# A change to a kernel

A Trainium2 kernel in raw Bass. Each change is traced through the code before it is run; then its result is given, and at the end why.

## The inputs

From the reference program:

~~~python
kernel_name = 'mk_gnn_preln_d2_gnn_r8_4cc603'
~~~

The reference program's inputs, by name, type and shape:

~~~text
x: float32 [6250, 64]
src: int32 [206250]
dst: int32 [206250]
edge_attr_16: float32 [206250, 16]
edge_weight: float32 [206250]
L0_gnn_ew1: float32 [145, 128]
L0_gnn_eb1: float32 [128]
L0_gnn_ew2: float32 [128, 128]
L0_gnn_eb2: float32 [128]
L0_gnn_nw1: float32 [192, 128]
L0_gnn_nb1: float32 [128]
L0_gnn_nw2: float32 [128, 64]
L0_gnn_nb2: float32 [64]
L1_gnn_W1: float32 [64, 128]
L1_gnn_a_src1: float32 [1, 4, 32]
L1_gnn_a_dst1: float32 [1, 4, 32]
L1_gnn_b1: float32 [128]
L1_gnn_W2: float32 [128, 64]
L1_gnn_a_src2: float32 [1, 1, 64]
L1_gnn_a_dst2: float32 [1, 1, 64]
L1_gnn_b2: float32 [64]
~~~

## The kernel

This version passes the check below. Parts that the changes do not touch are left out, as marked.

~~~python
import concourse.bass as bass
from concourse import mybir
from contextlib import ExitStack, contextmanager
F32 = mybir.dt.float32
BF16 = mybir.dt.bfloat16
I32 = mybir.dt.int32
ALU = mybir.AluOpType
ACT = mybir.ActivationFunctionType
AX = mybir.AxisListType
P = 128
N_NODES, N_EDGES = 6250, 206250
F_IN, F_HID, F_EDGE, CUTOFF = 64, 128, 16, 5.0
HEADS, CH, OUT_DIM, SLOPE = 4, 32, 64, 0.2
NT = -(-N_NODES // P)
# ... lines 15 to 17 left out
U = 4
GE = P * U
GE_BITS = 9
GROUPS = (N_EDGES + NT * (GE - 1)) // GE + 1
ROW_GROUPS = GROUPS + 2
BATCH = 26
REC = F_EDGE + 4
KX = F_IN + REC
# ... lines 26 to 31 stand in the diff
def part_words(heads):
    return -(-3 * heads // 2)
def row_words(heads, ch):
    return part_words(heads) + heads * (ch + 1)
class Group:
    def __init__(self, i, off, before):
        self.i, self.off, self.before = i, off, before
        self.at = off if i is None else i + off
    def slot(self, n):
        return self.off % n
    def done(self, per=1):
# ... lines 43 to 70 stand in the diff
    def __call__(self, ins):
        self.count += 1
        ins.then_inc(self.sem, 1)
        self.eng.wait_ge(self.sem, self.shift + self.count)
# ... lines 75 to 82 left out
def gnn_kernel(nc, x, src, dst, dst_next, attr, ew, ew1, eb1, ew2, eb2, nw1, nb1, nw2, nb2,
               W1, a_src1, a_dst1, b1, W2, a_src2, a_dst2, b2, out):
    ctx = ExitStack()
    with ctx:
# ... lines 87 to 97 left out
        tables = [dram(f"table{n}", [NT * P, row_words(*layer)]) for n, layer in enumerate(LAYERS)]
# ... lines 99 to 109 left out
        ident_b = sb("ident_b", [P, P], BF16)
        neg_ident = sb("neg_ident", [P, P], BF16)
        lanes = sb("lanes", [P, P])
        lanes_b = sb("lanes_b", [P, P], BF16)
# ... lines 114 to 136 left out
        first_node = sb("first_node", [P, ROW_GROUPS])
# ... lines 138 to 155 left out
        def carve(start, shape, dt=F32):
            words = 1
            for n in shape:
                words *= n
            words = words if dt != BF16 else words // 2
            v = arena[:, start:start + words]
            assert start + words <= ARENA, (start, shape)
            if dt != F32:
                v = v.bitcast(dt)
            names = " ".join("abcd"[:len(shape)])
            kw = {"abcd"[n]: shape[n] for n in range(len(shape))}
            return v.rearrange(f"p ({names}) -> p {names}", **kw), start + words
        at = 0
        src_i, at = carve(at, [COLS], I32)
        dst_i, at = carve(at, [COLS], I32)
        weight, at = carve(at, [COLS])
        bucket, at = carve(at, [COLS])
        lane_s, at = carve(at, [COLS])
        edge_d, at = carve(at, [COLS, 2])
        pos_s, at = carve(at, [COLS], I32)
        pos_d, at = carve(at, [COLS], I32)
        pos_f, at = carve(at, [COLS])
        hit, at = carve(at, [COLS])
        rank, at = carve(at, [COLS])
        dst_c, at = carve(at, [COLS], I32)
# ... lines 181 to 191 left out
        at = 0
        own_parts, at = carve(at, [NT, 3, F_HID], BF16)
        xg, at = carve(at, [4, U, KX])
        hot, at = carve(at, [4, U, P], BF16)
        hot_f, at = carve(at, [4, U, P])
        hot_t, at = carve(at, [2, GE], BF16)
        x_t, at = carve(at, [2, GE])
        mid_e, at = carve(at, [2, GE])
# ... lines 200 to 222 stand in the diff
        def S(name):
            if name not in s:
                s[name] = sem(name)
            return s[name]
        agg = acc[:, 0:NT * F_HID].rearrange("p (t f) -> p t f", f=F_HID)
        block = ctx.enter_context(nc.Block())
        def bucket_reg(eng, order, g):
            return eng.value_load(bucket_of[order][0:1, bass.ds(g.at, 1)], min_val=0, max_val=NT - 1)
        @block.sync
        def _(sp):
            sp.dma_start(src_i, src.rearrange("(p j) -> p j", p=P)).then_inc(S("src_in"), 16)
            sp.dma_start(dst_i, dst.rearrange("(p j) -> p j", p=P)).then_inc(S("dst_in"), 16)
            sp.dma_start(pos_d, dst_next.rearrange("(p j) -> p j", p=P)).then_inc(S("next_in"), 16)
            sp.dma_start(weight, ew.rearrange("(p j) -> p j", p=P)).then_inc(S("weight_in"), 16)
            sp.dma_start(xs, x.rearrange("(t p) f -> p t f", p=P)).then_inc(S("x_in"), 16)
# ... lines 238 to 275 left out
            sp.wait_ge(S("sorted_s"), 1)
            sp.wait_ge(S("arena_free"), 1)
            rs = rec_s.rearrange("(g p u) w -> g p u w", p=P, u=U)
            def load_records(of):
# ... lines 280 to 282 left out
                if g.back(4).exists():
                    sp.wait_ge(S("x_transposed"), g.back(4).done())
                    sp.wait_ge(S("lane_ready"), g.back(4).done())
# ... lines 286 to 288 left out
            for n, (heads, ch) in enumerate(LAYERS):
                row = row_words(heads, ch)
                sp.wait_ge(S("table_ready"), n + 1)
                sp.dma_start(tables[n].rearrange("(t p) f -> p t f", p=P),
                             tab[:, 0:NT * row].rearrange("p (t f) -> p t f", f=row)).then_inc(S("table_out"), 16)
                if n == 0:
                    sp.wait_ge(S("sorted_d"), 1)
                def load_ids(of):
                    g = of(0)
# ... lines 298 to 312 stand in the diff
        @block.gpsimd
        def _(pool):
            pool.memset(ident, 0.0).then_inc(S("const0"), 1)
            pool.memset(lower, 1.0).then_inc(S("const0"), 1)
# ... lines 317 to 402 left out
            def gather_h(of):
# ... lines 404 to 406 left out
                pool.wait_ge(S(f"rec_in{g.slot(4)}"), g.uses(4, 16))
                pool.sem_inc(S("pool_go"), 1)
# ... lines 409 to 416 left out
            for n, (heads, ch) in enumerate(LAYERS):
                row = row_words(heads, ch)
                node_in = hs if n == 0 else acc[:, 0:NT * F_HID].rearrange("p (t f) -> p t f", t=NT)
                tile_inputs("gat_in", n + 1, "gat_x", [(node_in, F_HID if n else F_IN)], "gat_t", n * NT)
                pool.wait_ge(S("table_out"), 16 * (n + 1))
                def gather_rows(of):
# ... lines 423 to 439 stand in the diff
            act.wait_ge(S("pos_ready_s"), 1)
            act.wait_ge(S("weight_in"), 16)
            def stage(i):
                for k in range(2):
                    cols = bass.ds((2 * i + k) * BATCH, BATCH)
# ... lines 445 to 447 left out
                    act.activation(rec[:, :, F_EDGE], weight[:, cols], ACT.Copy, scale=1.0 / CUTOFF).then_inc(S("staging"), 1)
                    act.activation(rec[:, :, F_EDGE + 1], lane_s[:, cols], ACT.Copy).then_inc(S("staging"), 1)
                    act.activation(rec[:, :, F_EDGE + 2].bitcast(I32), dst_c[:, cols], ACT.Copy).then_inc(S("staging"), 1)
                    act.activation(where[k], pos_s[:, cols], ACT.Copy).then_inc(S("staging"), 1)
                    act.wait_ge(S(f"attr_in{k}"), 16 * i + 16)
                    act.activation(rec[:, :, 0:F_EDGE], attr_in[k], ACT.Copy).then_inc(S("attr_used"), 1)
                    act.wait_ge(S("attr_used"), 2 * i + k + 3)
                    act.wait_ge(S("staging"), 8 * i + 4 * (k + 1))
                    act.sem_inc(S("staged_s"), 1)
# ... lines 457 to 493 left out
            def node_mlp(of):
                g = of(0)
                if g is not None:
# ... lines 497 to 499 left out
                    act.activation(tile_t[0:F_IN, g.slot(2), 0, :], ps[g.slot(2)][0:F_IN, 0:P], ACT.Copy).then_inc(S("node_tt"), 1)
                    act.activation(tile_t[:, g.slot(2), 1, :], ps[g.slot(2)][:, P:2 * P], ACT.Copy).then_inc(S("node_tt"), 1)
                g = of(1)
                if g is not None:
# ... lines 504 to 506 left out
                    act.activation(mid_t[:, g.slot(2), :], ps[2 + g.slot(2)][:, 0:P], ACT.Silu, bias=nb1_col).then_inc(S("node_act"), 1)
# ... lines 508 to 510 left out
            for n, (heads, ch) in enumerate(LAYERS):
                width = heads * ch
                k_in = F_IN if n == 0 else F_HID
                def gat_tiles(of):
                    g = of(0)
                    if g is not None:
                        act.wait_ge(S("gat_t"), g.done())
                        if g.back(2).exists():
                            act.wait_ge(S("gat_mm"), g.back(2).done())
# ... lines 520 to 556 stand in the diff
            for k in range(2):
                pe.wait_ge(S("counts_ready"), k + 1)
                pe.matmul(ps[7][:, 0:NB], lower, counts, start=True, stop=True)
                pe.matmul(ps[7][:, 256:256 + NB], ones, counts, start=True, stop=True).then_inc(S("prefix_ready"), 1)
# ... lines 561 to 564 left out
            def own_tiles(of):
# ... lines 566 to 572 left out
                if g is not None:
# ... lines 574 to 576 left out
                    pe.matmul(ps[2 + g.slot(2)][:, 0:F_HID], tile_t[0:F_IN, g.slot(2), 0, :], w_own, start=True, stop=True).then_inc(S("own_done"), 1)
# ... lines 578 to 580 left out
            def edge_mlp(of):
                g = of(0)
                if g is not None:
# ... lines 584 to 587 left out
                    for u in range(U):
                        mm = pe.transpose(ps[0][0:KX, u * P:(u + 1) * P], xg[:, g.slot(4), u, :], ident)
# ... lines 590 to 593 left out
                    for u in range(U):
                        mm = pe.transpose(ps[1][:, 0:GE // 2].bitcast(BF16)[:, u * P:(u + 1) * P], hot[:, g.slot(4), u, :], ident_b)
                    mm.then_inc(S("hot_transposed"), 1)
                g = of(1)
                if g is not None:
# ... lines 599 to 605 left out
                    for part in range(3):
                        mm = pe.matmul(ps[2 + r][:, :], own_parts[:, bass.ds(b, 1), part, :].rearrange("p a f -> p (a f)"), hot_t[:, r, :],
# ... lines 608 to 610 left out
                if g is not None:
# ... lines 612 to 618 left out
                    mm = pe.matmul(ps[4 + r][:, :].rearrange("p (u f) -> p u f", u=U), ones3,
                                   b_rows.unsqueeze(1).broadcast_to([3, U, F_HID]), start=False, stop=True,
                                   skip_group_check=True)
                    mm.then_inc(S("hidden2"), 1)
                g = of(3)
                if g is not None:
# ... lines 625 to 629 left out
                    for u in range(U):
                        mm = pe.matmul(ps[6 + r][:, 0:F_HID], hot_f[:, g.slot(4), u, :], msg[:, r, u, :],
# ... lines 632 to 660 left out
            for n, (heads, ch) in enumerate(LAYERS):
                row, width = row_words(heads, ch), heads * ch
                k_in = F_IN if n == 0 else F_HID
                def gat_tiles(of):
# ... lines 665 to 671 left out
                    if g is not None:
# ... lines 673 to 675 left out
                        pe.matmul(ps[2 + g.slot(2)][:, 0:width], tile_t[0:k_in, g.slot(2), 0, :], gat_w[n], start=True, stop=True).then_inc(S("gat_mm"), 1)
                pipelined(pe, NT, 1, gat_tiles, n * NT)
                rows_t = 3 * heads
                halves = 2 if heads > 1 else 1
# ... lines 680 to 709 stand in the diff
                                    pe.wait_ge(S(f"half_max{half}"), g.back(1).done())
# ... lines 711 to 721 stand in the diff
                                                   skip_group_check=True)
                                else:
# ... lines 724 to 755 stand in the diff
            link(dve.memset(zero, 0.0))
            link(dve.memset(w_edge, 0.0))
            dve.sem_inc(S("zero_ready"), 1)
            dve.wait_ge(S("const1"), 4)
            link(dve.tensor_copy(ident_b, ident))
# ... lines 761 to 763 left out
            for order, (name, key, lane, pos) in enumerate((("s", src_i, lane_s, pos_s), ("d", dst_i, None, pos_d))):
# ... lines 765 to 772 left out
                else:
# ... lines 774 to 776 left out
                    dve.sem_inc(S("falls_ready"), 1)
# ... lines 778 to 867 left out
            def edge_mlp(of):
# ... lines 869 to 884 left out
                if g is not None:
# ... lines 886 to 889 left out
                    to = agg[:, bass.ds(b, 1), :].rearrange("p a f -> p (a f)")
# ... lines 891 to 905 left out
            for n, (heads, ch) in enumerate(LAYERS):
                row, width = row_words(heads, ch), heads * ch
                tb = tab[:, 0:NT * row].rearrange("p (t f) -> p t f", f=row)
                at_s, at_f = part_words(heads), part_words(heads) + heads
                tb_parts = tab[:, 0:NT * row].bitcast(BF16).rearrange("p (t f) -> p t f", t=NT)[
                    :, :, 0:3 * heads].rearrange("p t (k h) -> p t k h", k=3)
                ac = acc[:, 0:NT * (width + heads)].rearrange("p (t h c) -> p t h c", t=NT, h=heads)
                plain = acc[:, 0:NT * width].rearrange("p (t f) -> p t f", t=NT)
                a_s = alpha_s[:, 0:NT * heads].rearrange("p (t h) -> p t h", h=heads)
                a_d = alpha_d[:, 0:NT * heads].rearrange("p (t h) -> p t h", h=heads)
                sh = shift[:, 0:NT * heads].rearrange("p (t h) -> p t h", h=heads)
                rs = rest[:, 0:NT * heads].rearrange("p (t h) -> p t h", h=heads)
                dp = dst_parts[:, 0:NT * 3 * heads].rearrange("p (t k h) -> p t k h", t=NT, k=3)
                def gat_tiles(of):
                    g = of(1)
                    if g is not None:
                        dve.wait_ge(S("gat_mm"), g.done())
                        dve.tensor_copy(tb[:, g.at, at_f:row], ps[2 + g.slot(2)][:, 0:width]).then_inc(S("gat_copied"), 1)
# ... lines 924 to 931 left out
                for value, to in ((a_s, tb_parts), (a_d, dp)):
                    link(dve.tensor_copy(rs, value))
                    for part in range(3):
                        link(dve.tensor_copy(to[:, :, part, :], rs))
                        if part < 2:
                            link(dve.tensor_tensor(rs, rs, to[:, :, part, :], ALU.subtract))
                link(dve.tensor_tensor(sh, a_s, a_d, ALU.add))
                link(dve.scalar_tensor_tensor(sh, sh, SLOPE, sh, ALU.mult, ALU.max))
                for h in range(heads):
                    link(dve.tensor_copy(ac[:, :, h, 0:ch], tb[:, :, at_f + h * ch:at_f + (h + 1) * ch]))
# ... lines 942 to 1051 stand in the diff
                res = tab[:, 0:NT * width].rearrange("p (t f) -> p t f", t=NT)
                for h in range(heads):
                    link(dve.tensor_tensor(res[:, :, h * ch:(h + 1) * ch], ac[:, :, h, 0:ch],
                                           rs[:, :, h:h + 1].broadcast_to([P, NT, ch]), ALU.mult))
                link(dve.tensor_tensor(res, res, gat_b[n].unsqueeze(1).broadcast_to([P, NT, width]), ALU.add))
                if n == 0:
                    link(dve.tensor_scalar(plain, res, 0.0, None, ALU.max))
                    dve.sem_inc(S("gat_in"), 1)
                else:
                    link(dve.tensor_tensor(hs, xs, res, ALU.add))
                    dve.sem_inc(S("out_ready"), 1)
# ... lines 1063 to 1090 left out
~~~

## The check

Each version is built for the chip and then run in the instruction-level simulator with its race detector on. The run must end, and the outputs must be finite and agree with the reference within bounds. A version can fail by a data race, a semaphore race, a deadlock, NaN or inf, wrong values, a read of memory that it has not written, or a refusal by the build. The simulator fills memory that was never written with NaN and refuses most reads of bytes that still belong to an earlier tile. The race detector takes semaphore waits and drains, with what follows from them, as order. Queue order serves between TensorE's matmuls and transposes, except in the row-tile case below; on another engine it does not order a compute instruction's write after an earlier compute instruction's read, whatever the distance. It also counts as data races, when nothing orders them, two engines on one PSUM bank and 32-partition quadrant, reads included; two matmuls from different row tiles of one tiling mode into one bank and quadrant; and two Pool instructions in which different Q7 cores both read or both write the same 16 partitions, the cores being counted from each operand's start partition. A wait on an engine's compute instruction covers its earlier compute instructions. Most reads of SBUF or PSUM bytes last written under another tensor's name are refused, padding included.

## Change 1, to the kernel above

~~~diff
--- before.py
+++ after.py
@@ -26,6 +26,8 @@
 BIG = float(2 ** 100)
 PEEL = 8
 UNROLL = 4
+SLOTS = 8
+MAX_STEPS, LOGIT_STEPS = 11, 4
 N_WEIGHTS = 19
 LAYERS = ((HEADS, CH), (1, OUT_DIM))
 LINEAR = COLS * P
@@ -43,28 +45,31 @@
         n = per * (self.before + self.off + 1)
         return n if self.i is None else self.i * per + n
     def uses(self, slots, per):
-        n = per * ((self.before + self.off) // slots + 1)
+        earlier = (self.before - self.slot(slots) + slots - 1) // slots
+        n = per * (earlier + self.off // slots + 1)
         return n if self.i is None else self.i * (per // slots) + n
     def back(self, n):
         return Group(self.i, self.off - n, self.before)
     def exists(self):
         return self.i is not None or self.off >= 0
-def pipelined(eng, items, depth, step, before=0):
+def pipelined(eng, items, depth, step, before=0, peel=PEEL, unroll=UNROLL):
     def lookup(i, t):
         def group_of(stage):
             if i is None and not 0 <= t - stage < items:
                 return None
             return Group(i, t - stage, before)
         return group_of
-    for t in range(PEEL):
+    for t in range(peel):
         step(lookup(None, t))
-    rounds = (items - PEEL) // UNROLL
+    rounds = (items - peel) // unroll
     with eng.Fori(0, rounds) as turn:
-        i = turn * UNROLL + PEEL
-        for k in range(UNROLL):
+        i = turn * unroll + peel
+        for k in range(unroll):
             step(lookup(i, k))
-    for t in range(PEEL + rounds * UNROLL, items + depth):
+    for t in range(peel + rounds * unroll, items + depth):
         step(lookup(None, t))
+def attention_pipeline(eng, depth, step, layer):
+    pipelined(eng, GROUPS, depth, step, layer * GROUPS, peel=2 * SLOTS, unroll=SLOTS)
 class Chain:
     def __init__(self, eng, sem):
         self.eng, self.sem, self.count, self.shift = eng, sem, 0, 0
@@ -200,23 +205,22 @@
         msg, at = carve(at, [2, U, F_HID])
         lane_e, at = carve(at, [2, U], BF16)
         at = 0
-        a_hot, at = carve(at, [4, U, P], BF16)
+        a_hot, at = carve(at, [SLOTS, U, P], BF16)
         a_hot_f, at = carve(at, [4, U, P])
-        a_hot_t, at = carve(at, [4, GE], BF16)
+        turned, at = carve(at, [SLOTS, 2, GE], BF16)
         miss, at = carve(at, [4, U, P], BF16)
-        ids, at = carve(at, [4, U, 2])
+        ids, at = carve(at, [SLOTS, U, 2])
         a_lane, at = carve(at, [4, U], BF16)
-        logits_t, at = carve(at, [2, GE], BF16)
         logit, at = carve(at, [4, U * HEADS])
         logit2, at = carve(at, [4, U * HEADS])
         part_max, at = carve(at, [4, 2 * HEADS])
         new_max, at = carve(at, [4, HEADS])
         new_shift, at = carve(at, [4, HEADS])
-        shrink, at = carve(at, [4, HEADS])
+        shrink, at = carve(at, [SLOTS, HEADS])
         left, at = carve(at, [4, HEADS])
         look, at = carve(at, [4, 3 * 2 * HEADS], BF16)
-        g_rows, at = carve(at, [6, U * row_words(*LAYERS[0])])
-        g_msg, at = carve(at, [2, U * (F_HID + HEADS)])
+        g_rows, at = carve(at, [SLOTS, U * row_words(*LAYERS[0])])
+        g_msg, at = carve(at, [4, U * (F_HID + HEADS)])
         ps_all = ctx.enter_context(nc.psum_tensor("ps_all", [P, 8 * 512], F32))[:, :]
         ps = [ps_all[:, 512 * n:512 * (n + 1)] for n in range(8)]
         s = {}
@@ -298,15 +302,16 @@
                     if g is None:
                         return
                     first = sp.value_load(first_edge[0:1, bass.ds(g.at, 1)], min_val=0, max_val=LINEAR)
-                    if g.back(4).exists():
-                        sp.wait_ge(S("a_lane_ready"), g.back(4).done())
+                    r = g.slot(SLOTS)
+                    if g.back(SLOTS).exists():
+                        sp.wait_ge(S("a_lane_ready"), g.back(SLOTS).done())
                         sp.sem_inc(S("sp_go"), 1)
-                        sp.wait_ge(S(f"gathered_{g.slot(4)}"), g.back(4).uses(4, 16 * U))
+                        sp.wait_ge(S(f"gathered_{r}"), g.back(SLOTS).uses(SLOTS, 16 * U))
                         sp.sem_inc(S("sp_go"), 1)
-                    sp.dma_start(ids[:, g.slot(4), :, :].rearrange("p u w -> p (u w)"),
+                    sp.dma_start(ids[:, r, :, :].rearrange("p u w -> p (u w)"),
                                  rec_d[bass.ds(first, GE), :].rearrange("(p u) w -> p (u w)", u=U)
-                                 ).then_inc(S(f"ids_in_{g.slot(4)}"), 16)
-                pipelined(sp, GROUPS, 0, load_ids, n * GROUPS)
+                                 ).then_inc(S(f"ids_in_{r}"), 16)
+                attention_pipeline(sp, 0, load_ids, n)
             sp.wait_ge(S("out_ready"), 1)
             sp.dma_start(out.rearrange("(t p) f -> p t f", p=P), hs).then_inc(S("out_done"), 16)
             sp.wait_ge(S("out_done"), 16)
@@ -423,17 +428,18 @@
                     g = of(0)
                     if g is None:
                         return
-                    if g.back(4).exists():
-                        pool.wait_ge(S("msg_ready"), g.back(4).done())
-                        pool.wait_ge(S("logits_transposed"), g.back(4).done())
-                    pool.wait_ge(S(f"ids_in_{g.slot(4)}"), g.uses(4, 16))
+                    r = g.slot(SLOTS)
+                    if g.back(SLOTS).exists():
+                        pool.wait_ge(S("msg_ready"), g.back(SLOTS).done())
+                        pool.wait_ge(S("turned"), g.back(SLOTS).done())
+                    pool.wait_ge(S(f"ids_in_{r}"), g.uses(SLOTS, 16))
                     pool.sem_inc(S("pool_go"), 1)
                     for u in range(U):
                         pool.indirect_dma_start(
-                            g_rows[:, g.slot(4), u * row:(u + 1) * row], None, tables[n],
-                            bass.IndirectOffsetOnAxis(ap=ids[:, g.slot(4), u, 1:2].bitcast(I32), axis=0)
-                        ).then_inc(S(f"gathered_{g.slot(4)}"), 16)
-                pipelined(pool, GROUPS, 0, gather_rows, n * GROUPS)
+                            g_rows[:, r, u * row:(u + 1) * row], None, tables[n],
+                            bass.IndirectOffsetOnAxis(ap=ids[:, r, u, 1:2].bitcast(I32), axis=0)
+                        ).then_inc(S(f"gathered_{r}"), 16)
+                attention_pipeline(pool, 0, gather_rows, n)
         @block.scalar
         def _(act):
             act.sem_inc(S("attr_used"), 2)
@@ -520,37 +526,36 @@
                         act.activation(tile_t[0:k_in, g.slot(2), 0, :], ps[g.slot(2)][0:k_in, 0:P], ACT.Copy).then_inc(S("gat_tt"), 1)
                 pipelined(act, NT, 0, gat_tiles, n * NT)
                 def attend(of):
-                    g = of(0)
+                    g = of(5)
                     if g is not None:
-                        r = g.slot(4)
+                        act.wait_ge(S("max_step"), g.done(MAX_STEPS))
+                        if g.back(SLOTS).exists():
+                            act.wait_ge(S("a_shrunk"), g.back(SLOTS).done())
+                        act.activation(shrink[:, g.slot(SLOTS), 0:heads], left[:, g.slot(4), 0:heads], ACT.Exp
+                                       ).then_inc(S("shrink_ready"), 1)
+                    g = of(1)
+                    if g is not None:
                         act.wait_ge(S("a_hot_ready"), g.done())
                         if g.back(4).exists():
                             act.wait_ge(S("shown"), g.back(4).done())
+                        act.activation(miss[:, g.slot(4)], a_hot[:, g.slot(SLOTS)], ACT.Copy, scale=-1.0, bias=1.0
+                                       ).then_inc(S("miss_ready"), 1)
+                        act.wait_ge(S("turned"), g.done())
+                        if g.back(SLOTS).exists():
+                            act.wait_ge(S("looked_up"), g.back(SLOTS).done())
+                            act.wait_ge(S("shown"), g.back(SLOTS).done())
+                        act.activation(turned[:, g.slot(SLOTS)].rearrange("p k e -> p (k e)"),
+                                       ps[(4, 7)[g.slot(2)]].bitcast(BF16), ACT.Copy).then_inc(S("turned_copied"), 1)
+                    g = of(6)
+                    if g is not None:
+                        if g.back(4).exists():
                             act.wait_ge(S("a_summed"), g.back(4).done())
-                        act.activation(miss[:, r], a_hot[:, r], ACT.Copy, scale=-1.0, bias=1.0).then_inc(S("miss_ready"), 1)
-                        act.activation(a_hot_f[:, r], a_hot[:, r], ACT.Copy).then_inc(S("a_hot_f_ready"), 1)
-                        act.wait_ge(S("a_hot_transposed"), g.done())
-                        if g.back(4).exists():
-                            act.wait_ge(S("looked_up"), g.back(4).done())
-                        act.activation(a_hot_t[:, r, :], ps[4][:, 0:GE // 2].bitcast(BF16), ACT.Copy).then_inc(S("a_hot_t_ready"), 1)
-                    g = of(1)
-                    if g is not None:
-                        rows = 3 * heads
-                        act.wait_ge(S("logits_transposed"), g.done())
-                        if g.back(2).exists():
-                            act.wait_ge(S("shown"), g.back(2).done())
-                        act.activation(logits_t[0:rows, g.slot(2), :], ps[7][0:rows, 0:GE // 2].bitcast(BF16), ACT.Copy
-                                       ).then_inc(S("logits_t_ready"), 1)
-                    g = of(3)
-                    if g is not None:
-                        r = g.slot(4)
-                        act.wait_ge(S("logit_ready"), g.done())
-                        if g.back(2).exists():
-                            act.wait_ge(S("a_summed"), g.back(2).done())
-                        m = g_msg[:, g.slot(2), 0:U * (width + heads)].rearrange("p (u h c) -> p u h c", u=U, h=heads)
-                        act.activation(m[:, :, :, ch], logit[:, r, 0:U * heads].rearrange("p (u h) -> p u h", u=U), ACT.Exp).then_inc(S("exp_ready"), 1)
-                        act.activation(shrink[:, r, 0:heads], left[:, r, 0:heads], ACT.Exp).then_inc(S("shrink_ready"), 1)
-                pipelined(act, GROUPS, 3, attend, n * GROUPS)
+                        act.activation(a_hot_f[:, g.slot(4)], a_hot[:, g.slot(SLOTS)], ACT.Copy).then_inc(S("a_hot_f_ready"), 1)
+                        act.wait_ge(S("logit_step"), g.done(LOGIT_STEPS))
+                        m = g_msg[:, g.slot(4), 0:U * (width + heads)].rearrange("p (u h c) -> p u h c", u=U, h=heads)
+                        act.activation(m[:, :, :, ch], logit[:, g.slot(4), 0:U * heads].rearrange("p (u h) -> p u h", u=U), ACT.Exp
+                                       ).then_inc(S("exp_ready"), 1)
+                attention_pipeline(act, 6, attend, n)
         @block.tensor
         def _(pe):
             pe.wait_ge(S("const1"), 4)
@@ -680,30 +685,46 @@
                 pe.wait_ge(S("table_ready"), n + 1)
                 pe.wait_ge(S("picks_ready"), 6)
                 def attend(of):
-                    g = of(0)
-                    if g is not None:
-                        pe.wait_ge(S("a_hot_ready"), g.done())
-                        if g.back(1).exists():
-                            pe.wait_ge(S("a_hot_t_ready"), g.back(1).done())
-                        for u in range(U):
-                            mm = pe.transpose(ps[4][:, 0:GE // 2].bitcast(BF16)[:, u * P:(u + 1) * P], a_hot[:, g.slot(4), u, :], ident_b)
-                        mm.then_inc(S("a_hot_transposed"), 1)
                     g = of(1)
                     if g is not None:
-                        r = g.slot(4)
-                        pe.wait_ge(S(f"gathered_{r}"), g.uses(4, 16 * U))
+                        r = g.slot(SLOTS)
+                        bank = ps[(4, 7)[g.slot(2)]].bitcast(BF16)
+                        if g.back(2).exists():
+                            pe.wait_ge(S("turned_copied"), g.back(2).done())
+                        pe.wait_ge(S("a_hot_ready"), g.done())
+                        for u in range(U):
+                            pe.transpose(bank[:, u * P:(u + 1) * P], a_hot[:, r, u, :], ident_b)
+                        pe.wait_ge(S(f"gathered_{r}"), g.uses(SLOTS, 16 * U))
+                        for u in range(U):
+                            mm = pe.transpose(bank[:, GE + u * P:GE + (u + 1) * P],
+                                              g_rows[:, r, u * row:u * row + P // 2].bitcast(BF16), ident_b)
+                        mm.then_inc(S("turned"), 1)
+                    g = of(5)
+                    if g is not None:
+                        pe.wait_ge(S("max_step"), g.done(MAX_STEPS))
                         if g.back(1).exists():
-                            pe.wait_ge(S("logits_t_ready"), g.back(1).done())
+                            pe.wait_ge(S("logit_step"), g.back(1).done(LOGIT_STEPS))
+                        lk = look[:, g.slot(4), 0:6 * heads].rearrange("p (k w) -> p k w", k=3)
                         for u in range(U):
-                            mm = pe.transpose(ps[7][:, 0:GE // 2].bitcast(BF16)[:, u * P:(u + 1) * P],
-                                              g_rows[:, r, u * row:u * row + P // 2].bitcast(BF16), ident_b)
-                        mm.then_inc(S("logits_transposed"), 1)
+                            for part in range(3):
+                                mm = pe.matmul(ps[5][:, u * 2 * heads:(u + 1) * 2 * heads], turned[:, g.slot(SLOTS), 0, u * P:(u + 1) * P],
+                                               lk[:, part, :], start=(part == 0), stop=(part == 2))
+                        mm.then_inc(S("looked_up"), 1)
+                    g = of(7)
+                    if g is not None:
+                        out_w = width + heads
+                        pe.wait_ge(S("a_hot_f_ready"), g.done())
+                        pe.wait_ge(S("msg_ready"), g.done())
+                        if g.back(1).exists():
+                            pe.wait_ge(S("a_added"), g.back(1).done())
+                        for u in range(U):
+                            mm = pe.matmul(ps[6][:, 0:out_w], a_hot_f[:, g.slot(4), u, :], g_msg[:, g.slot(4), u * out_w:(u + 1) * out_w],
+                                           start=(u == 0), stop=(u == U - 1))
+                        mm.then_inc(S("a_summed"), 1)
                     g = of(2)
                     if g is not None:
-                        r = g.slot(2)
-                        b = bucket_reg(pe, 1, g)
                         pe.wait_ge(S("miss_ready"), g.done())
-                        pe.wait_ge(S("logits_t_ready"), g.done())
+                        pe.wait_ge(S("turned_copied"), g.done())
                         for half in range(halves):
                             if halves == 2:
                                 if g.back(1).exists():
@@ -711,11 +732,12 @@
                             elif g.back(2).exists():
                                 pe.wait_ge(S("half_max0"), g.back(2).done())
                             for u in range(half * (U // halves), (half + 1) * (U // halves)):
-                                bank = ps[u] if halves == 2 else ps[r]
+                                bank = ps[u] if halves == 2 else ps[g.slot(2)]
                                 at = 0 if halves == 2 else u * P
                                 for h in range(heads):
                                     pe.matmul(bank[:, at + h * P:at + (h + 1) * P], picks[n][:, h, :],
-                                              logits_t[0:rows_t, r, u * P:(u + 1) * P], start=(at + h == 0), stop=False, skip_group_check=True)
+                                              turned[0:rows_t, g.slot(SLOTS), 1, u * P:(u + 1) * P],
+                                              start=(at + h == 0), stop=False, skip_group_check=True)
                                 if halves == 2:
                                     mm = pe.matmul(bank.rearrange("p (h e) -> p h e", h=heads), miss[:, g.slot(4), u, :],
                                                    neg_ident.unsqueeze(1).broadcast_to([P, heads, P]), start=False, stop=True,
@@ -724,32 +746,7 @@
                                     mm = pe.matmul(bank[:, at:at + P], miss[:, g.slot(4), u, :], neg_ident,
                                                    start=False, stop=(u == U - 1), skip_group_check=True)
                             mm.then_inc(S("shown" if half == halves - 1 else "shown_half"), 1)
-                    g = of(3)
-                    if g is not None:
-                        r = g.slot(4)
-                        pe.wait_ge(S("look_ready"), g.done())
-                        pe.wait_ge(S("a_hot_t_ready"), g.done())
-                        if g.back(1).exists():
-                            pe.wait_ge(S("logit_ready"), g.back(1).done())
-                        lk = look[:, r, 0:6 * heads].rearrange("p (k w) -> p k w", k=3)
-                        for u in range(U):
-                            for part in range(3):
-                                mm = pe.matmul(ps[5][:, u * 2 * heads:(u + 1) * 2 * heads], a_hot_t[:, r, u * P:(u + 1) * P],
-                                               lk[:, part, :], start=(part == 0), stop=(part == 2))
-                        mm.then_inc(S("looked_up"), 1)
-                    g = of(4)
-                    if g is not None:
-                        r = g.slot(2)
-                        out_w = width + heads
-                        pe.wait_ge(S("a_hot_f_ready"), g.done())
-                        pe.wait_ge(S("msg_ready"), g.done())
-                        if g.back(1).exists():
-                            pe.wait_ge(S("a_added"), g.back(1).done())
-                        for u in range(U):
-                            mm = pe.matmul(ps[6][:, 0:out_w], a_hot_f[:, g.slot(4), u, :], g_msg[:, r, u * out_w:(u + 1) * out_w],
-                                           start=(u == 0), stop=(u == U - 1))
-                        mm.then_inc(S("a_summed"), 1)
-                pipelined(pe, GROUPS, 4, attend, n * GROUPS)
+                attention_pipeline(pe, 7, attend, n)
         @block.vector
         def _(dve):
             link = Chain(dve, S("dve_step"))
@@ -942,110 +939,137 @@
                 link(dve.memset(ac[:, :, :, ch:ch + 1], 1.0))
                 dve.sem_inc(S("table_ready"), 1)
                 halves = 2 if heads > 1 else 1
+                def one_hots(g):
+                    if g is None:
+                        return
+                    r = g.slot(SLOTS)
+                    dve.wait_ge(S(f"ids_in_{r}"), g.uses(SLOTS, 16))
+                    dve.tensor_scalar(a_lane[:, g.slot(4), :], ids[:, r, :, 0], first_node[:, bass.ds(g.at, 1)], None, ALU.subtract
+                                      ).then_inc(S("a_lane_ready"), 1)
+                    yield
+                    if g.back(SLOTS).exists():
+                        dve.wait_ge(S("turned"), g.back(SLOTS).done())
+                        dve.wait_ge(S("a_hot_f_ready"), g.back(SLOTS).done())
+                        dve.wait_ge(S("miss_ready"), g.back(SLOTS).done())
+                    dve.wait_ge(S("a_lane_ready"), g.done())
+                    dve.tensor_tensor(a_hot[:, r], lanes_b.unsqueeze(1).broadcast_to([P, U, P]),
+                                      a_lane[:, g.slot(4), :].unsqueeze(2).broadcast_to([P, U, P]), ALU.is_equal
+                                      ).then_inc(S("a_hot_ready"), 1)
+                def largest_shares(g):
+                    if g is None:
+                        return
+                    halves = 2 if heads > 1 else 1
+                    pm = part_max[:, g.slot(4), 0:halves * heads].rearrange("p (k h) -> p k h", k=halves)
+                    if halves == 1:
+                        dve.wait_ge(S("shown"), g.done())
+                        dve.tensor_reduce(pm[:, 0, :], ps[g.slot(2)], op=ALU.max, axis=AX.X).then_inc(S("half_max0"), 1)
+                        return
+                    for half, name in enumerate(("shown_half", "shown")):
+                        shown = ps_all[:, half * 1024:(half + 1) * 1024].rearrange("p (u h e) -> p h u e", u=2, h=heads)
+                        dve.wait_ge(S(name), g.done())
+                        dve.tensor_reduce(pm[:, half, :], shown, op=ALU.max, axis=AX.XY).then_inc(S(f"half_max{half}"), 1)
+                        yield
+                def new_shifts(g):
+                    if g is None:
+                        return
+                    step = S("max_step")
+                    def after(k):
+                        dve.wait_ge(step, g.back(1).done(MAX_STEPS) + k)
+                    b = bucket_reg(dve, 1, g)
+                    here = sh[:, bass.ds(b, 1), :].rearrange("p a h -> p (a h)")
+                    dst_share = a_d[:, bass.ds(b, 1), :].rearrange("p a h -> p (a h)")
+                    parts_here = dp[:, bass.ds(b, 1), :, :].rearrange("p a k h -> p (a k) h")
+                    r = g.slot(4)
+                    lk = look[:, r, 0:6 * heads].rearrange("p (k w) -> p k w", k=3)
+                    pm = part_max[:, r, 0:halves * heads].rearrange("p (k h) -> p k h", k=halves)
+                    nm, ns = new_max[:, r, 0:heads], new_shift[:, r, 0:heads]
+                    lf = left[:, r, 0:heads]
+                    if g.back(4).exists():
+                        dve.wait_ge(S("looked_up"), g.back(4).done())
+                        dve.wait_ge(S("shrink_ready"), g.back(4).done())
+                    dve.tensor_scalar(lk[:, :, 0:heads], parts_here, 1.0, None, ALU.mult).then_inc(step, 1)
+                    dve.wait_ge(S(f"half_max{halves - 1}"), g.done())
+                    dve.tensor_tensor(nm, pm[:, 0, :], pm[:, halves - 1, :], ALU.max).then_inc(step, 1)
+                    yield
+                    after(2)
+                    dve.tensor_tensor(nm, nm, dst_share, ALU.add).then_inc(step, 1)
+                    yield
+                    after(3)
+                    dve.scalar_tensor_tensor(nm, nm, SLOPE, nm, ALU.mult, ALU.max).then_inc(step, 1)
+                    yield
+                    after(4)
+                    dve.tensor_tensor(ns, nm, here, ALU.max).then_inc(step, 1)
+                    yield
+                    after(5)
+                    dve.tensor_tensor(lf, here, ns, ALU.subtract).then_inc(step, 1)
+                    dve.tensor_copy(lk[:, 0, heads:], ns).then_inc(step, 1)
+                    yield
+                    after(7)
+                    dve.tensor_scalar(here, ns, 1.0, None, ALU.mult).then_inc(step, 1)
+                    dve.tensor_tensor(nm, ns, lk[:, 0, heads:], ALU.subtract).then_inc(step, 1)
+                    yield
+                    after(9)
+                    dve.tensor_copy(lk[:, 1, heads:], nm).then_inc(step, 1)
+                    yield
+                    after(10)
+                    dve.tensor_tensor(lk[:, 2, heads:], nm, lk[:, 1, heads:], ALU.subtract).then_inc(step, 1)
+                def logits(g):
+                    if g is None:
+                        return
+                    step = S("logit_step")
+                    def after(k):
+                        dve.wait_ge(step, g.back(1).done(LOGIT_STEPS) + k)
+                    r = g.slot(4)
+                    rows = g_rows[:, g.slot(SLOTS), 0:U * row].rearrange("p (u w) -> p u w", u=U)
+                    found = ps[5][:, 0:U * 2 * heads].rearrange("p (u w) -> p u w", u=U)
+                    lg = logit[:, r, 0:U * heads].rearrange("p (u h) -> p u h", u=U)
+                    l2 = logit2[:, r, 0:U * heads].rearrange("p (u h) -> p u h", u=U)
+                    dve.wait_ge(S("looked_up"), g.done())
+                    dve.tensor_tensor(l2, rows[:, :, at_s:at_f], found[:, :, 0:heads], ALU.add).then_inc(step, 1)
+                    yield
+                    if g.back(4).exists():
+                        dve.wait_ge(S("exp_ready"), g.back(4).done())
+                    after(1)
+                    dve.scalar_tensor_tensor(lg, l2, SLOPE, l2, ALU.mult, ALU.max).then_inc(step, 1)
+                    yield
+                    after(2)
+                    dve.tensor_tensor(l2, lg, found[:, :, heads:], ALU.subtract).then_inc(step, 1)
+                    yield
+                    after(3)
+                    dve.tensor_scalar(lg, l2, 0.0, None, ALU.min).then_inc(step, 1)
+                def messages(g):
+                    if g is None:
+                        return
+                    rows = g_rows[:, g.slot(SLOTS), 0:U * row].rearrange("p (u w) -> p u w", u=U)
+                    m = g_msg[:, g.slot(4), 0:U * (width + heads)].rearrange("p (u h c) -> p u h c", u=U, h=heads)
+                    dve.wait_ge(S("exp_ready"), g.done())
+                    dve.tensor_tensor(m[:, :, :, 0:ch], rows[:, :, at_f:row].rearrange("p u (h c) -> p u h c", h=heads),
+                                      m[:, :, :, ch:ch + 1].broadcast_to([P, U, heads, ch]), ALU.mult).then_inc(S("msg_ready"), 1)
+                def sums(g):
+                    if g is None:
+                        return
+                    b = bucket_reg(dve, 1, g)
+                    to = ac[:, bass.ds(b, 1), :, :].rearrange("p a h c -> p (a h) c")
+                    if g.back(1).exists():
+                        dve.wait_ge(S("a_added"), g.back(1).done())
+                    dve.wait_ge(S("shrink_ready"), g.done())
+                    dve.tensor_tensor(to, to, shrink[:, g.slot(SLOTS), 0:heads].unsqueeze(2).broadcast_to([P, heads, ch + 1]), ALU.mult
+                                      ).then_inc(S("a_shrunk"), 1)
+                    yield
+                    dve.wait_ge(S("a_summed"), g.done())
+                    dve.wait_ge(S("a_shrunk"), g.done())
+                    dve.tensor_tensor(to, to, ps[6][:, 0:width + heads].rearrange("p (h c) -> p h c", h=heads), ALU.add
+                                      ).then_inc(S("a_added"), 1)
                 def attend(of):
-                    now, maxed, looked, summed = of(0), of(2), of(3), of(4)
-                    if now is not None:
-                        g, r = now, now.slot(4)
-                        dve.wait_ge(S(f"ids_in_{r}"), g.uses(4, 16))
-                        dve.tensor_scalar(a_lane[:, r, :], ids[:, r, :, 0], first_node[:, bass.ds(g.at, 1)], None, ALU.subtract
-                                          ).then_inc(S("a_lane_ready"), 1)
-                        if g.back(4).exists():
-                            dve.wait_ge(S("a_hot_transposed"), g.back(4).done())
-                            dve.wait_ge(S("miss_ready"), g.back(4).done())
-                            dve.wait_ge(S("a_hot_f_ready"), g.back(4).done())
-                        dve.wait_ge(S("a_lane_ready"), g.done())
-                        dve.tensor_tensor(a_hot[:, r], lanes_b.unsqueeze(1).broadcast_to([P, U, P]),
-                                          a_lane[:, r, :].unsqueeze(2).broadcast_to([P, U, P]), ALU.is_equal).then_inc(S("a_hot_ready"), 1)
-                    chain_a, chain_b = [], []
-                    if maxed is not None:
-                        g, r = maxed, maxed.slot(4)
-                        b = bucket_reg(dve, 1, g)
-                        here = sh[:, bass.ds(b, 1), :].rearrange("p a h -> p (a h)")
-                        dst_share = a_d[:, bass.ds(b, 1), :].rearrange("p a h -> p (a h)")
-                        parts_here = dp[:, bass.ds(b, 1), :, :].rearrange("p a k h -> p (a k) h")
-                        lk = look[:, r, 0:6 * heads].rearrange("p (k w) -> p k w", k=3)
-                        pm = part_max[:, r, 0:halves * heads].rearrange("p (k h) -> p k h", k=halves)
-                        nm, ns = new_max[:, r, 0:heads], new_shift[:, r, 0:heads]
-                        lf = left[:, r, 0:heads]
-                        if g.back(4).exists():
-                            dve.wait_ge(S("looked_up"), g.back(4).done())
-                            dve.wait_ge(S("shrink_ready"), g.back(4).done())
-                        dve.tensor_scalar(lk[:, :, 0:heads], parts_here, 1.0, None, ALU.mult).then_inc(S("dst_parts_in"), 1)
-                        for half in range(halves):
-                            dve.wait_ge(S("shown" if half == halves - 1 else "shown_half"), g.done())
-                            if halves == 2:
-                                shown = ps_all[:, half * 1024:(half + 1) * 1024].rearrange("p (u h e) -> p h u e", u=2, h=heads)
-                                dve.tensor_reduce(pm[:, half, :], shown, op=ALU.max, axis=AX.XY).then_inc(S(f"half_max{half}"), 1)
-                            else:
-                                dve.tensor_reduce(pm[:, half, :], ps[g.slot(2)], op=ALU.max, axis=AX.X).then_inc(S(f"half_max{half}"), 1)
-                        step = S("max_step")
-                        chain_a = [
-                            lambda: dve.tensor_tensor(nm, pm[:, 0, :], pm[:, halves - 1, :], ALU.max),
-                            lambda: dve.tensor_tensor(nm, nm, dst_share, ALU.add),
-                            lambda: dve.scalar_tensor_tensor(nm, nm, SLOPE, nm, ALU.mult, ALU.max),
-                            lambda: dve.tensor_tensor(ns, nm, here, ALU.max),
-                            lambda: dve.tensor_tensor(lf, here, ns, ALU.subtract),
-                            lambda: dve.tensor_scalar(here, ns, 1.0, None, ALU.mult),
-                            lambda: dve.tensor_copy(lk[:, 0, heads:], ns),
-                            lambda: dve.tensor_tensor(nm, ns, lk[:, 0, heads:], ALU.subtract),
-                            lambda: dve.tensor_copy(lk[:, 1, heads:], nm),
-                            lambda: dve.tensor_tensor(lk[:, 2, heads:], nm, lk[:, 1, heads:], ALU.subtract),
-                        ]
-                        steps_a = len(chain_a)
-                    if looked is not None:
-                        g2, r2 = looked, looked.slot(4)
-                        rows = g_rows[:, r2, 0:U * row].rearrange("p (u w) -> p u w", u=U)
-                        lk2 = ps[5][:, 0:U * 2 * heads].rearrange("p (u w) -> p u w", u=U)
-                        lg = logit[:, r2, 0:U * heads].rearrange("p (u h) -> p u h", u=U)
-                        l2 = logit2[:, r2, 0:U * heads].rearrange("p (u h) -> p u h", u=U)
-                        if g2.back(4).exists():
-                            dve.wait_ge(S("exp_ready"), g2.back(4).done())
-                        dve.wait_ge(S("looked_up"), g2.done())
-                        chain_b = [
-                            lambda: dve.tensor_tensor(l2, rows[:, :, at_s:at_f], lk2[:, :, 0:heads], ALU.add),
-                            lambda: dve.scalar_tensor_tensor(lg, l2, SLOPE, l2, ALU.mult, ALU.max),
-                            lambda: dve.tensor_tensor(l2, lg, lk2[:, :, heads:], ALU.subtract),
-                            lambda: dve.tensor_scalar(lg, l2, 0.0, None, ALU.min),
-                        ]
-                    for k in range(max(len(chain_a), len(chain_b))):
-                        if k < len(chain_a):
-                            if k == 0:
-                                dve.wait_ge(S(f"half_max{halves - 1}"), maxed.done())
-                            else:
-                                dve.wait_ge(S("max_step"), maxed.back(1).done(steps_a) + k)
-                            ins = chain_a[k]()
-                            ins.then_inc(S("max_step"), 1)
-                        if k < len(chain_b):
-                            if k > 0:
-                                dve.wait_ge(S("logit_step"), looked.back(1).done(4) + k)
-                            ins = chain_b[k]()
-                            ins.then_inc(S("logit_step"), 1)
-                            if k == len(chain_b) - 1:
-                                dve.wait_ge(S("logit_step"), looked.done(4))
-                                dve.sem_inc(S("logit_ready"), 1)
-                    if maxed is not None:
-                        dve.wait_ge(S("max_step"), maxed.done(steps_a))
-                        dve.wait_ge(S("dst_parts_in"), maxed.done())
-                        dve.sem_inc(S("look_ready"), 1)
-                    if looked is not None:
-                        m = g_msg[:, looked.slot(2), 0:U * (width + heads)].rearrange("p (u h c) -> p u h c", u=U, h=heads)
-                        dve.wait_ge(S("exp_ready"), looked.done())
-                        dve.tensor_tensor(m[:, :, :, 0:ch], rows[:, :, at_f:row].rearrange("p u (h c) -> p u h c", h=heads),
-                                          m[:, :, :, ch:ch + 1].broadcast_to([P, U, heads, ch]), ALU.mult).then_inc(S("msg_ready"), 1)
-                    if summed is not None:
-                        g = summed
-                        b = bucket_reg(dve, 1, g)
-                        if g.back(1).exists():
-                            dve.wait_ge(S("a_added"), g.back(1).done())
-                        dve.wait_ge(S("shrink_ready"), g.done())
-                        to = ac[:, bass.ds(b, 1), :, :].rearrange("p a h c -> p (a h) c")
-                        dve.tensor_tensor(to, to, shrink[:, g.slot(4), 0:heads].unsqueeze(2).broadcast_to([P, heads, ch + 1]), ALU.mult
-                                          ).then_inc(S("a_shrunk"), 1)
-                        dve.wait_ge(S("a_summed"), g.done())
-                        dve.wait_ge(S("a_shrunk"), g.done())
-                        dve.tensor_tensor(to, to, ps[6][:, 0:width + heads].rearrange("p (h c) -> p h c", h=heads), ALU.add
-                                          ).then_inc(S("a_added"), 1)
-                pipelined(dve, GROUPS, 4, attend, n * GROUPS)
+                    hot, large, shifts = one_hots(of(0)), largest_shares(of(3)), new_shifts(of(4))
+                    logs, adds = logits(of(6)), sums(of(8))
+                    for part in (shifts, hot, logs, shifts, adds, logs, shifts, logs, shifts, adds, logs,
+                                 shifts, large, shifts, large):
+                        next(part, None)
+                    messages(of(6))
+                    for part in (shifts, hot, shifts):
+                        next(part, None)
+                attention_pipeline(dve, 8, attend, n)
                 dve.wait_ge(S("a_added"), GROUPS * (n + 1))
                 link(dve.tensor_scalar(rs, ac[:, :, :, ch], 1e-16, None, ALU.add))
                 link(dve.reciprocal(rs, rs))
~~~

### Trace

1. The diff, in order.
- Constants: `SLOTS = 8`, `MAX_STEPS = 11`, `LOGIT_STEPS = 4`.
- `Group.uses` counts the earlier layer per slot. `pipelined` takes `peel` and `unroll`, and `attention_pipeline` passes 16 and 8.
- Arena: `a_hot`, `turned`, `ids`, `shrink`, `g_rows` get 8 slots and `g_msg` gets 4. `turned` replaces `a_hot_t` and `logits_t`.
- sync and gpsimd: `ids_in_r` and `gathered_r` with r in 0..7.
- scalar: shrink at lag 5, miss and turned copy at lag 1, `a_hot_f` and exp at lag 6.
- tensor: both transposes into bank 4 or 7 at lag 1, lookup in bank 5 at lag 5, sum in bank 6 at lag 7, shown in banks 0-3 at lag 2.
- vector: generators for hot (lag 0), shares (3), shifts (4), logits (6), sums (8), and messages (6) called directly.

2. Counts. GROUPS = (206250 + 49*511)//512 + 1 = 452. Rounds = 436//8 = 54, and the tail starts at t = 448. In the loop i = 16, 24, ..., a multiple of 8, so `off % 8`, `% 4` and `% 2` give true slots. The deepest back-reference at t = 16 is lag 8 with back 8, which is group 0, so `exists()` being always true in the loop is sound.

3. `uses`. 452 % 8 = 4, so in layer 0 slots 0-3 are used 57 times and slots 4-7 56 times. `earlier` gives (452+7)//8 = 57 for slot 0 and (452-4+7)//8 = 56 for slot 4. In layer 0 it is (7 - slot)//8 = 0. Middle trip: tensor lag 1, i = 16, off = -1 is slot 7, giving 64*0 + 16*8 = 128, the second use by group 15. For sync back(8) at group 16: off -8 gives 0 + 128, the second use of slot 0. Both match. The four-slot users outside attention get `earlier` = 0 when `before` is 0.

4. Space, in words. `a_hot` 2048, `a_hot_f` 2048, `turned` 4096, `miss` 1024, small buffers 360 (64+8+64+64+32+16+16+32+16+48), `g_rows` 8*4*138 = 4416, `g_msg` 2112. The total is 16104. The edge layout of the same arena, which passed its assert, already takes 9408+1344+1024+2048+512+1024+1024+1024+4 = 17412. It fits.

5. Generator part counts. `new_shifts` has 7 yields, so 8 parts; `shifts` appears 6 times in the first list and 2 in the second. `logits` has 4 parts and 4 calls. `sums` has 2 and 2, `one_hots` 2 and 2. `largest_shares` with two halves needs 2 and gets 2; with one half it finishes at its first call. Nothing is left unissued.

6. `max_step` values. Part 1 makes 2, then 3, 4, 5, then 7 (left, copy), 9 (here, nm), 10, 11, which is `MAX_STEPS`. Waits: after(2) before the add, 3, 4, 5 before `lf` reads `ns`, 7 before `here` is overwritten and `lk[:, 0]` is read, 9 and 10. Does `here` see group g-1's write? after(4) is g-1's full 11 plus 4, so yes. `logit_step` is 1, 2, 3, 4 with the waits at 1, 2, 3.

7. Could the vector queue deadlock? Trip t:
- Logits(t-6) need `looked_up`, from tensor trip t-1. That needs `max_step`(t-6), vector trip t-2, and `logit_step`(t-7), vector trip t-1.
- Sums(t-8) need `a_summed`, tensor trip t-1, which needs `msg_ready`(t-8) from trip t-2 and `a_added`(t-9) from trip t-1.
- Shares(t-3) need `shown`, tensor trip t-1, which needs `turned_copied`(t-3), scalar trip t-2, and `half_max`(t-4), vector trip t-1.
- Messages(t-6) need `exp_ready`, scalar trip t. Before it, scalar waits for `a_hot_ready`(t-1), made at the end of vector trip t-1, and `turned`(t-1), the first work of tensor trip t. It then waits for `logit_step`(t-6), all four of which are issued before `messages(of(6))`.
- `turned`(t-1) needs `gathered`(t-1), which needs `msg_ready`(t-9) and `turned`(t-9).
Every dependency points to earlier issue, so there is no cycle.

8. Eight-slot reuse. `g_rows`: pool waits `msg_ready`(g-8) and `turned`(g-8); the logits read precedes the message on the vector queue and is covered. `ids`: sync waits `a_lane_ready` and `gathered` of g-8. `a_hot`: the vector waits `turned`, `a_hot_f_ready`, `miss_ready` of g-8, its three readers. `turned`: scalar waits `looked_up` and `shown` of g-8. `shrink`: `a_shrunk`(g-8).

9. Four-slot reuse. `a_lane` is written with no wait on a_hot(g-4)'s read. Is that a same-engine write after read? Each hot(g') waits `a_lane_ready` of g', and a_lane(g-3) was issued after a_hot(g-4), so that wait covers it. `part_max`(g) against the read by g-4 is covered by group g-1's `after` waits in the same trip. `left` and `look` wait `shrink_ready` and `looked_up` of g-4. `logit` waits `exp_ready`(g-4). `logit2`: `looked_up`(g) follows tensor's wait on `logit_step`(g-1). `g_msg`: scalar waits `a_summed`(g-4) before exp, and messages wait on that exp. `a_hot_f` and `miss` wait `a_summed` and `shown` of g-4.

10. PSUM. Banks 4 and 7: tensor waits `turned_copied`(g-2). Bank 5: `logit_step`(g-1) full. Bank 6: `a_added`(g-1). Banks 0-3: `half_max` of g-1, or g-2 in layer 1. The eight transposes fill 1024 bf16 columns, exactly one 2 KiB bank; the Trainium skill's PSUM page says transposes packed in one bank are fine because nothing accumulates. Unit-step runs of 128 are aligned pairs.

11. DMA semaphores. The next four gathers on `gathered_r` are issued only after `turned`(g-8), which followed tensor's wait for the full count, and need ids that sync loads only after its own wait. `ids_in_r` is raised again only after both its waiters have passed. No shared count can be met early.

12. The scalar copy now reads all 128 PSUM partitions, where it used to read `0:rows`. Are rows past `3 * heads` written? The transposes write P rows. They hold halves of fp32 words seen as bf16, and some such patterns are NaN. Is any of this consumed? The matmul reads only `turned[0:rows_t, ..., 1, ...]`, and half 0 is a one-hot. So no NaN reaches a result. The transposes themselves already move the same patterns; whether a plain scalar copy of them is objected to is not settled by the lines.

13. Layer change. Layer 1's first eight groups skip the reuse waits. Sync waits `table_ready` 2, pool `table_out`, and the vector `a_added` = 452; the last `a_added` follows `a_summed`, `shown`, `looked_up` and every copy feeding them, so all layer 0 uses are over. Semaphores: seven names go, ten come, net three more; the total cannot be formed. Two bucket registers are now live together, a small addition.

14. Weighing. The riskiest new access is the full-bank copy into `turned`. Its order closes on `act.wait_ge(S("turned"), g.done())` and `pe.wait_ge(S("turned_copied"), g.back(2).done())`, and its stray rows are never consumed. What remains is a possible objection to NaN patterns in that copy, or a limit on semaphores or registers. The forecast is a pass.

Verdict before the run: it passes the check (chance of passing: 83 in 100).

### Result

The version produced NaN or inf.

~~~text
NonfiniteError: ps_all has 106 nan elements, 0.08087158203125%
~~~

## Trying a fix

Step 12 found it: 106 of 128 * 1024 elements is 0.08087158203125%, exactly the full-bank BF16 view of `ps_all` that the scalar copy into `turned` reads. A repair can keep that copy's second half to the `3 * heads` rows that the matmul uses.

~~~diff
--- before.py
+++ after.py
@@ -545,6 +545,8 @@
                             act.wait_ge(S("looked_up"), g.back(SLOTS).done())
                             act.wait_ge(S("shown"), g.back(SLOTS).done())
-                        act.activation(turned[:, g.slot(SLOTS)].rearrange("p k e -> p (k e)"),
-                                       ps[(4, 7)[g.slot(2)]].bitcast(BF16), ACT.Copy).then_inc(S("turned_copied"), 1)
+                        bank = ps[(4, 7)[g.slot(2)]].bitcast(BF16)
+                        act.activation(turned[:, g.slot(SLOTS), 0, :], bank[:, 0:GE], ACT.Copy)
+                        act.activation(turned[0:3 * heads, g.slot(SLOTS), 1, :], bank[0:3 * heads, GE:2 * GE], ACT.Copy
+                                       ).then_inc(S("turned_copied"), 1)
                     g = of(6)
                     if g is not None:
~~~

The first copy reads only the transposed one-hots, the second only rows holding the bf16 logit parts, so neither meets a stray pattern. `turned_copied` still rises once per group, on the second copy, and a wait on it covers the first. Both copies follow the same waits, and no space or semaphore is added. The rows left unwritten in `turned` are never read. What remains is a later race or limit that the early stop hid; a pass is likely. Chance of passing: 85 in 100.

The patched version passed the check.

The pass confirms that narrowing the scalar copy was enough; the patched version was not run on a chip. The patch only quiets the check: it removes the read that the check reported and mends nothing that a result depends on. It keeps both transposes in one bank and the eight slots. It gives up the single whole-bank copy, so scalar now issues two per group. The one increment on the second stands for both. Results are unchanged, since the dropped rows were never consumed. No other printed scalar copy reads transposed fp32 words through a bf16 view.

## Why change 1 failed

The deciding rule is the check's own: NaN or inf fails a version by itself, apart from wrong values, and here it applied to what a scalar copy reads, consumed later or not. The transposes move the same patterns in the first kernel and in the patched version, and both pass.

Before the change, `ps[7][0:rows, 0:GE // 2]` kept the scalar engine off the fp32 rows.

By the code a chip would not be harmed (not run): the stray rows are never consumed, and the Trainium skill's ScalarE page gives NaN a per-function constant, not a fault.

The trace in hindsight. Step 12 went wrong at its end. It found the widened read and saw that "some such patterns are NaN", then tested only whether `turned[0:rows_t, ..., 1, ...]` consumes them. It left a plain scalar copy of them "not settled by the lines", and step 14 forecast a pass.

The printed material pointed further. The check lists NaN or inf beside wrong values, and the removed copy was confined to `0:rows`. An estimate was also at hand. In layer 0 each edge brings 64 words, of which 6 hold bf16 parts and 58 are fp32. With their low halves taken as evenly spread, and 254 of 65536 bf16 patterns being NaN, 58 × 512 × 254 / 65536 is about 115 in one group. That the copy would meet NaN patterns was near certain, though the trace treated it as a small remainder.

Step 2 also names a back-reference that no stage makes, lag 8 with back 8. The deepest one printed at t = 16 is `g.back(SLOTS)` at lag 5, which is group 3, so its conclusion about `exists()` stands.

Steps 8 and 10 hold: the waits that they name order the copies in the patched version too.

To carry over. When a change widens a copy over fp32 data viewed as bf16, estimate how many low halves are NaN patterns and treat that copy's read as a failure of this check, even if no later instruction uses those rows and a transpose of the same patterns passes.
